# Tail of the pipeline: the last pair brought onto the steady schedule, operand sums made one chunk at a time, and the final stores and `vt` copies re-divided

A Trainium2 kernel in raw Bass, reviewed for correctness before it was run.

## The reference

~~~python
import numpy as np
import jax
import jax.numpy as jnp
def _softmax(x, axis=-1):
    return jax.nn.softmax(x, axis=axis)
def _gelu(x):
    return jax.nn.gelu(x, approximate=True)
def _silu(x):
    return jax.nn.silu(x)
def _sigmoid(x):
    return jax.nn.sigmoid(x)
def _layernorm(x, axis=-1, eps=1e-05):
    m = jnp.mean(x, axis=axis, keepdims=True)
    v = jnp.var(x, axis=axis, keepdims=True)
    return (x - m) / jnp.sqrt(v + eps)
def _scatter_add(tgt, idx, src, axis=0):
    return tgt.at[idx].add(src)
def _segment_sum(src, seg, n):
    return jax.ops.segment_sum(src, seg, n)
kernel_name = 'mk_adaln_ffn_d1_seqx_r4_418668'
def setup_inputs(seed: int=0):
    np.random.seed(seed)
    _w = jnp.asarray
    def _rec_inputs():
        import jax
        import jax.numpy as jnp
        _rk = jax.random.key(seed)
        x = -0.000125 + 0.9999 * jax.random.normal(jax.random.fold_in(_rk, 1), (32, 64, 1024), jnp.float32)
        _lenS = 64 - jax.random.randint(jax.random.fold_in(_rk, 7), (32,), 0, max(1, 64 // 4) + 1, jnp.int32)
        _lenS2 = 64 - jax.random.randint(jax.random.fold_in(_rk, 8), (32,), 0, max(1, 64 // 4) + 1, jnp.int32)
        itok_B_0_7 = jax.random.randint(jax.random.fold_in(_rk, 11), (32,), 0, 8, jnp.int32)
        return (x, itok_B_0_7)
    x, itok_B_0_7 = _rec_inputs()
    def _L0_cond_setup():
        import jax, jax.numpy as jnp
        import numpy as np
        TOP_K = 2
        LANG_BIAS = 5.0
        SCALING = 32.0 / 16.0
        LANGUAGE_PAD_ID = -1
        key = jax.random.key(seed)
        ks = jax.random.split(key, 6)
        B, T, D, O, E, R = (4, 512, 1024, 1024, 8, 16)
        x = jax.random.normal(ks[0], (B, T, D), dtype=jnp.float32)
        language_ids = jax.random.randint(ks[1], (B,), 0, E).astype(jnp.int64)
        W = jax.random.normal(ks[2], (O, D), dtype=jnp.float32) * (1.0 / np.sqrt(D))
        Wr = jax.random.normal(ks[3], (E, D), dtype=jnp.float32) * (1.0 / np.sqrt(D))
        A = jax.random.normal(ks[4], (E, R, D), dtype=jnp.float32) * (1.0 / np.sqrt(D))
        Bm = jax.random.normal(ks[5], (O, R), dtype=jnp.float32) * 0.0
        Bm = jnp.broadcast_to(Bm, (E, O, R)) + jax.random.normal(ks[5], (E, O, R), dtype=jnp.float32) * 0.02
        return {'x': x, 'language_ids': language_ids, 'W': W, 'Wr': Wr, 'A': A, 'B': Bm}
    _L0_cond_all = _L0_cond_setup()
    _L0_cond_in = {k: v for k, v in _L0_cond_all.items() if k in ('W', 'Wr', 'A', 'B')}
    del _L0_cond_all
    def _L0_ffn_setup():
        import jax, jax.numpy as jnp
        import numpy as np
        SCALE = 16.0 / 8.0
        key = jax.random.key(seed)
        ks = jax.random.split(key, 6)
        B, S, IN, OUT, E, R = (4, 512, 1024, 1024, 4, 8)
        x = jax.random.normal(ks[0], (B, S, IN), dtype=jnp.float32)
        W = jax.random.normal(ks[1], (OUT, IN), dtype=jnp.float32) * 0.02
        b = jax.random.normal(ks[2], (OUT,), dtype=jnp.float32) * 0.02
        A = jax.random.normal(ks[3], (E, R, IN), dtype=jnp.float32) * 0.02
        Bm = jax.random.normal(ks[4], (E, OUT, R), dtype=jnp.float32) * 0.02
        Wr = jax.random.normal(ks[5], (E, IN), dtype=jnp.float32) * 0.02
        return {'x': x, 'W': W, 'b': b, 'A': A, 'Bm': Bm, 'Wr': Wr}
    _L0_ffn_all = _L0_ffn_setup()
    _L0_ffn_in = {k: v for k, v in _L0_ffn_all.items() if k in ('W', 'b', 'A', 'Bm', 'Wr')}
    del _L0_ffn_all
    return {'x': x, 'itok_B_0_7': itok_B_0_7, 'L0_cond_W': _L0_cond_in['W'], 'L0_cond_Wr': _L0_cond_in['Wr'], 'L0_cond_A': _L0_cond_in['A'], 'L0_cond_B': _L0_cond_in['B'], 'L0_ffn_W': _L0_ffn_in['W'], 'L0_ffn_b': _L0_ffn_in['b'], 'L0_ffn_A': _L0_ffn_in['A'], 'L0_ffn_Bm': _L0_ffn_in['Bm'], 'L0_ffn_Wr': _L0_ffn_in['Wr']}
def reference(x, itok_B_0_7, L0_cond_W, L0_cond_Wr, L0_cond_A, L0_cond_B, L0_ffn_W, L0_ffn_b, L0_ffn_A, L0_ffn_Bm, L0_ffn_Wr):
    import jax
    import jax.numpy as jnp
    def _L0_cond_ref(x, language_ids, W, Wr, A, B):
        import jax, jax.numpy as jnp
        import numpy as np
        TOP_K = 2
        LANG_BIAS = 5.0
        SCALING = 32.0 / 16.0
        LANGUAGE_PAD_ID = -1
        base = jnp.einsum('btd,od->bto', x, W)
        E = Wr.shape[0]
        logits = jnp.einsum('btd,ed->bte', x.astype(jnp.float32), Wr.astype(jnp.float32))
        expert_targets = language_ids
        valid = expert_targets >= 0
        tgt = jnp.where(valid, expert_targets, 0)
        bias = jax.nn.one_hot(tgt, E, dtype=logits.dtype) * LANG_BIAS
        bias = jnp.where(valid[:, None], bias, 0.0)
        logits = logits + bias[:, None, :]
        topw, topi = jax.lax.top_k(logits, TOP_K)
        weights = jax.nn.softmax(topw, axis=-1)
        gates = jnp.sum(jax.nn.one_hot(topi, E, dtype=weights.dtype) * weights[..., None], axis=-2)
        gates = gates.astype(x.dtype)
        h = jnp.einsum('btd,erd->bter', x, A)
        lora_out = jnp.einsum('bter,bte,eor->bto', h, gates, B)
        return base + SCALING * lora_out
    def _L0_ffn_ref(x, W, b, A, Bm, Wr):
        import jax, jax.numpy as jnp
        import numpy as np
        SCALE = 16.0 / 8.0
        base_out = jnp.einsum('bsi,oi->bso', x, W) + b
        gates = jax.nn.softmax(jnp.einsum('bsi,ei->bse', x, Wr), axis=-1)
        proj_r = jnp.einsum('bsi,eri->bser', x, A)
        lora_out = jnp.einsum('bser,eor->bseo', proj_r, Bm)
        lora_mix = jnp.einsum('bse,bseo->bso', gates * SCALE, lora_out)
        return base_out + lora_mix
    x = x + _L0_ffn_ref(_L0_cond_ref(x, itok_B_0_7, L0_cond_W, L0_cond_Wr, L0_cond_A, L0_cond_B), L0_ffn_W, L0_ffn_b, L0_ffn_A, L0_ffn_Bm, L0_ffn_Wr)
    return x
_drawn_inputs = setup_inputs
def setup_inputs(seed=0):
    import zlib
    import numpy as np
    out = dict(_drawn_inputs(seed))
    spreads = {}
    factors = {'L0_cond_Wr': 6.978, 'L0_ffn_b': 3.315, 'L0_ffn_Wr': 3.433}
    for name, (base, spread) in spreads.items():
        noise = np.random.default_rng([zlib.crc32(name.encode()), seed]).standard_normal(out[name].shape)
        drawn = base * np.exp(spread * noise) if base else spread * noise
        out[name] = jnp.asarray(drawn.astype(out[name].dtype))
    for name, factor in factors.items():
        out[name] = (out[name] * factor).astype(out[name].dtype)
    return out
~~~

## The kernel before

This version passed the check below.

Parts that the change does not touch are left out, as marked.

~~~python
import concourse.bass as bass
from concourse import mybir
from contextlib import ExitStack
def adaln_ffn_kernel(nc, part_2, part_1, part_3, part_4, tokens, gate_proj, mix_rows, language, out):
    F32 = mybir.dt.float32
    F32R = mybir.dt.float32r
    I32 = mybir.dt.int32
    U32 = mybir.dt.uint32
    ALU = mybir.AluOpType
    ACT = mybir.ActivationFunctionType
    AX = mybir.AxisListType
    P = 128
    BANK = 512
    D = out.shape[1]
    KC = D // P
    HALF = KC // 2
    TILES = out.shape[0] // P
    PAIRS = TILES // 2
    E1 = 8
    ER1 = gate_proj.shape[2] - E1
    R1 = ER1 // E1
    E2 = 4
    MIX = mix_rows.shape[0]
# ... lines 24 to 26 left out
    LANG_BIAS = 5.0
    HB = part_4.shape[2]
    HZ = D // 2
    HSEC = HB - HZ
    ROWS_A = HALF * P
    MCOLS = 2 * HB
    WIDE = 354
    HTAIL = HB - WIDE
    ZT = HZ - WIDE
    GH = (ER1 + E1) // 2
    NARROW = GH + HTAIL
    GATE_AT = WIDE - GH
    SEC_AT = GH + ZT
    STORED = 3 * P
    CUT = (0, 2 * P, HB)
    WARM_UP = 7
    STEPS_F = 7 * HALF
    RING = 6
# ... lines 45 to 49 left out
    S_MADE = {S2: 2, S1: 2, S3: 3, S4: 4}
    S_NO_FIRST = {S2: 1, S1: 2, S3: 3, S4: 4}
    S_NO = {S2: 1, S3: 2, S1: 3, S4: 4}
    BANK_A, BANK_B, BANK_C, BANK_D, BANK_T, BANK_U, BANK_WARM = 3, 0, 1, 2, 4, 7, 7
    BANK_NA, BANK_NB, BANK_NC = 6, 7, 4
    FIRST_BANK = (0, 0, 1, 1)
    SECOND_BANK = (2, 3, 6, 7)
    RT_BANK = 4
    ctx = ExitStack()
    with ctx:
        def sb(name, shape, dt=F32):
            return ctx.enter_context(nc.sbuf_tensor(name, shape, dt))
        def sem(name):
            return ctx.enter_context(nc.semaphore(name))
# ... lines 64 to 68 left out
        with nc.sbuf_tensor("c_plain", [P, 4, HALF, HB], F32) as c_plain:
# ... lines 70 to 95 left out
        with nc.sbuf_tensor("bt_high", [P, KC, P], F32R) as bt_high, \
                nc.sbuf_tensor("bt_low", [P, KC, P], F32R) as bt_low:
            pass
        stage = sb("stage", [P, 2, D])
        IN_W = ROWS_A + P + HB
        with nc.sbuf_tensor("in_1", [P, HALF, IN_W], F32) as in_1, \
                nc.sbuf_tensor("in_2", [P, HALF, IN_W], F32) as in_2, \
                nc.sbuf_tensor("in_3", [P, HALF, 2 * ROWS_A + HB], F32) as in_3, \
                nc.sbuf_tensor("in_4", [P, HALF, HB], F32) as in_4, \
                nc.sbuf_tensor("a_sum", [P, HALF, ROWS_A], F32) as a_sum, \
                nc.sbuf_tensor("a_high", [P, RING, ROWS_A], F32R) as a_high, \
                nc.sbuf_tensor("a_low", [P, RING, ROWS_A], F32R) as a_low, \
                nc.sbuf_tensor("b_high", [P, RING, HB], F32R) as b_high, \
                nc.sbuf_tensor("b_low", [P, RING, HB], F32R) as b_low:
# ... lines 110 to 135 left out
        sums = ctx.enter_context(nc.psum_tensor("sums", [P, 8, BANK], F32))
# ... lines 137 to 149 left out
        A_OF = {Q_P2: a12, Q_P1: a11, Q_P5: s1, Q_P3: s4, Q_P6: s2, Q_P7: s3, Q_P4: a22}
        B_OF = {Q_P2: b21, Q_P1: b11, Q_P5: t1, Q_P3: b22, Q_P6: t2, Q_P7: t3, Q_P4: t4}
        LOW_RANK = {Q_P2: HALF, Q_P1: 0, Q_P5: 0, Q_P3: HALF}
# ... lines 153 to 162 left out
        TN_ORDER = (T1, T3, T2, T4)
# ... lines 164 to 267 left out
        ut_low_ready = sem("ut_low_ready")
        y_small_ready = sem("y_small_ready")
        neg_max_ready = sem("neg_max_ready")
        y_exp_ready = sem("y_exp_ready")
        v_turned = sem("v_turned")
        v_rounded = sem("v_rounded")
        vt_ready = sem("vt_ready")
        tails_done = sem("tails_done")
        a_done = sem("a_done")
        b_done = sem("b_done")
        c_done = sem("c_done")
        d_done = sem("d_done")
        tails_out = sem("tails_out")
# ... lines 281 to 297 left out
        def tail_of_tile(t, a, b):
            return sums[:, BANK_T + t, 0:2 * NARROW].rearrange("p (h c) -> p h c", h=2)[:, :, a:b]
        def z_of(t, a, b):
            return t.rearrange("p (h c) -> p h c", h=2)[:, :, a:b]
        rows_tail = rows[:, :, :].rearrange("p t (h c) -> p t h c", h=2)[:, :, :, WIDE:HZ]
# ... lines 303 to 342 left out
        def sync_program(sp):
# ... lines 344 to 351 left out
            for k in range(HALF):
                sp.dma_start(in_4[:, k, :], part_4[k]).then_inc(here_4[k], 16)
            sp.dma_start(gate_in, gate_proj.rearrange("p k c -> p (k c)")).then_inc(gate_here, 16)
            sp.dma_start(mix_in, mix_rows).then_inc(mix_here, 16)
            sp.dma_start(lang_i[:, :], language).then_inc(lang_here, 16)
            for odd in range(2):
                sp.dma_start(rows[:, odd, :], tokens[odd]).then_inc(x_here[odd], 16)
            def load_pair(j):
                sp.wait_ge(s_made, 4 * j)
# ... lines 361 to 363 left out
            def store(j):
                sp.wait_ge(tails_out, j + 1)
                sp.wait_ge(a_out, j + 1)
                sp.wait_ge(c_out, j + 1)
                sp.dma_start(out[bass.ds(2 * j * P, P), :], rows[:, 0, :]).then_inc(stored[0], 16)
                sp.wait_ge(b_out, j + 1)
                sp.wait_ge(d_out, j + 1)
                sp.dma_start(out[bass.ds((2 * j + 1) * P, P), :], rows[:, 1, :]).then_inc(stored[1], 16)
            def store_last(j):
                def block_out(t, h):
                    at = stored_at(h)
                    return sp.dma_start(out[(2 * j + t) * P:(2 * j + t + 1) * P, at], rows[:, t, at])
                def tail_out(t):
                    return sp.dma_start(z_of(out[(2 * j + t) * P:(2 * j + t + 1) * P, :], STORED, HZ),
                                        z_of(rows[:, t, :], STORED, HZ))
                sp.wait_ge(tails_out, j + 1)
                tail_out(0).then_inc(stored[0], 16)
                tail_out(1).then_inc(stored[1], 16)
                sp.wait_ge(d_out, j + 1)
                block_out(1, 1).then_inc(stored[1], 16)
                sp.wait_ge(b_out, j + 1)
                block_out(1, 0).then_inc(stored[1], 16)
                sp.wait_ge(c_out, j + 1)
                block_out(0, 1).then_inc(stored[0], 16)
            sp.wait_ge(s_split, 4)
            load_pair(1)
# ... lines 390 to 417 left out
        def scalar_program(act):
# ... lines 419 to 548 left out
            def pair(j, first=False, second=False, last=False):
# ... lines 550 to 568 left out
                if not first:
                    act.wait_ge(stored[1], 16 * j)
                act.wait_ge(p1_done, j + 1)
                copy(rows[:, 1, wide_at(0)], bank(BANK_A)).then_inc(r1_read, 1)
                if first:
                    act.wait_ge(t4_made, 1)
                    round_t(T4, C11)
                if steady and not last:
                    round_next(j + 1, S2, p6_done)
                if steady and not last:
                    act.wait_ge(p2_done, j + 1)
                    round_x(j + 1, 0)
                if steady and not last:
                    act.wait_ge(u_half_turned, j - 1)
                    copy(half_of(ut_high, 0), ut_plain_half(0)).then_inc(ut_half_high, 1)
                act.wait_ge(u_turned, j + 1)
                if steady and not last:
                    copy(half_of(ut_high, 1), ut_plain_half(1)).then_inc(ut_high_ready, 1)
                else:
                    copy(ut_high[:, :, :], ut_psum).then_inc(ut_high_ready, 1)
                if second:
                    round_tn(T4, t4n_made)
                    round_next(j + 1, S2, p6_done)
# ... lines 592 to 594 left out
                                               bias=neg_max[:, t:t + 1], accum_out=y_sum[:, t:t + 1])
                ins.then_inc(y_exp_ready, 1)
                if not steady:
                    act.wait_ge(p2_done, j + 1)
                    round_x(j + 1, 0)
                act.wait_ge(v_turned, j + 1)
                copy(vt[2 * ER2:3 * ER2, :, :], vt_plain[0:ER2, :, :])
                copy(vt[0:ER2, :, :], vt_plain[0:ER2, :, :]).then_inc(v_rounded, 1)
                if not first and not last:
                    round_next(j + 1, S3, p7_done)
                if not steady:
                    if not first:
                        act.wait_ge(stored[0], 16 * j)
                    act.wait_ge(tails_done, j + 1)
                    copy(rows_tail, tails(GH, SEC_AT)).then_inc(tails_copied, 1)
# ... lines 610 to 612 left out
                if not first:
                    act.wait_ge(stored[0], 16 * j)
                act.wait_ge(a_done, j + 1)
                copy(rows[:, 0, wide_at(0)], bank(BANK_A)).then_inc(a_out, 1)
                if first:
                    round_next(j + 1, S2, p6_done)
# ... lines 619 to 623 left out
            with act.Fori(2, PAIRS - 1) as j:
                pair(j)
            pair(PAIRS - 1, last=True)
            act.wait_ge(a_out, PAIRS)
            act.wait_ge(tails_out, PAIRS)
            act.dma_start(out[(TILES - 2) * P:(TILES - 1) * P, stored_at(0)], rows[:, 0, stored_at(0)])\
                .then_inc(stored_a, 16)
        def vector_program(dve):
            dve.wait_ge(ident_made, 2)
            nc.vector.tensor_scalar(vt[3 * ER2:MIX, :, :], ident[3 * ER2:MIX, :].unsqueeze(1).to_broadcast([2, 2, P]),
                                    0.0, 1.0, ALU.mult, ALU.add).then_inc(ones_made, 1)
            def low_part(dst, src, high):
                return nc.vector.tensor_tensor(dst, src, as_f32(high), ALU.subtract)
            def minus(dst, a, b):
                return nc.vector.tensor_tensor(dst, a, b, ALU.subtract)
            dve.wait_ge(here_2_first[1], 16)
            nc.vector.tensor_copy(b_high[:, 0, 0:CUT[1]], b21[:, 0, 0:CUT[1]]).then_inc(first_b_high, 1)
            dve.wait_ge(first_high, 1)
            low_part(a_low[:, 0, 2 * P:ROWS_A], a12[:, 0, 2 * P:ROWS_A], a_high[:, 0, 2 * P:ROWS_A])\
                .then_inc(first_low, 1)
            dve.wait_ge(first_b_high, 1)
            low_part(b_low[:, 0, 0:CUT[1]], b21[:, 0, 0:CUT[1]], b_high[:, 0, 0:CUT[1]]).then_inc(first_low, 1)
            dve.wait_ge(first_high, 2)
            low_part(a_low[:, 0, 0:2 * P], a12[:, 0, 0:2 * P], a_high[:, 0, 0:2 * P]).then_inc(first_low, 1)
            dve.wait_ge(first_high, 3)
            low_part(b_low[:, 0, CUT[1]:HB], b21[:, 0, CUT[1]:HB], b_high[:, 0, CUT[1]:HB]).then_inc(first_low, 1)
            dve.wait_ge(first_high, 4)
            low_part(bt_low[:, HALF, :], low_rank_in[Q_P2][:, 0, :], bt_high[:, HALF, :]).then_inc(op_split, 1)
            def split_step(n):
# ... lines 653 to 658 left out
                dve.wait_ge(op_b_high, n - 1)
                low_part(b_low[:, n % RING, :], B_OF[q][:, k, :], b_high[:, n % RING, :]).then_inc(op_split, 1)
            def add_identity(c):
                diagonal = c_plain[:, c, :, :].rearrange("p k c -> p (k c)")
# ... lines 663 to 666 left out
            def make_s1_t1(k):
                dve.wait_ge(here_3[k], 16)
                nc.vector.tensor_tensor(s1[:, k, :], a21[:, k, :], a22[:, k, :], ALU.add).then_inc(f_s1, 1)
                minus(t1[:, k, :], b12[:, k, :], b11[:, k, :]).then_inc(f_t1, 1)
            def make_s2(k):
                dve.wait_ge(f_s1, k + 1)
                minus(s2[:, k, :], s1[:, k, :], a11[:, k, :]).then_inc(f_s2, 1)
            def make_s4(k, n=1):
                dve.wait_ge(f_s2, k + n)
                minus(s4[:, k:k + n, :], a12[:, k:k + n, :], s2[:, k:k + n, :]).then_inc(f_s4, n)
            def make_t2(k, n=1):
                for i in range(k, k + n):
                    dve.wait_ge(here_4[i], 16)
                dve.wait_ge(f_t1, k + n)
                minus(t2[:, k:k + n, :], b22[:, k:k + n, :], t1[:, k:k + n, :]).then_inc(f_t2, n)
            def make_s3():
                dve.wait_ge(f_s1, HALF)
                minus(s3, a11, a21).then_inc(f_s3, HALF)
            def make_t3():
                dve.wait_ge(f_t1, HALF)
                minus(t3, b22, b12).then_inc(f_t3, HALF)
            def make_t4():
                dve.wait_ge(f_t2, HALF)
                minus(t4, b21, t2).then_inc(f_t4, HALF)
            def add_out(q, c, lower, onto):
                if lower:
                    dve.wait_ge(stepped, (q + 1) * HALF)
                else:
                    dve.wait_ge(upper_done, q + 1)
                for p in range(2):
# ... lines 697 to 702 left out
            def split_s(j, n, plain=s_plain, no=S_NO):
                dve.wait_ge(s_rounded, 4 * j + no[n])
                low_part(s_low[:, n, :, :], plain[:, n, :, :], s_high[:, n, :, :]).then_inc(s_split, 1)
            TAIL_ORDER = (C11, C12, C22, C21)
            def add_s(j, n, plain, x=stage):
# ... lines 708 to 725 left out
            MADE = (S1, S2, S3, S4)
# ... lines 727 to 729 left out
            def split_block(n, c):
                dve.wait_ge(cw_rounded, n + 1)
                low_part(cw_low[n][:, :, :], wide_of(c), cw_high[n][:, :, :]).then_inc(cw_split, 1)
            def split_t(n, c):
                dve.wait_ge(t_rounded, n + 1)
                low_part(t_low[n][:, :, :], wide_of(c), t_high[n][:, :, :]).then_inc(t_split, 1)
            def make_t(dst, a, b, made):
                minus(wide_of(dst), wide_of(a), wide_of(b)).then_inc(made, 1)
            dve.wait_ge(here_2[1], 16)
            nc.vector.tensor_copy(b_high[:, 1, :], b21[:, 1, :]).then_inc(second_b_high, 1)
            dve.wait_ge(second_b_high, 1)
            low_part(b_low[:, 1, :], b21[:, 1, :], b_high[:, 1, :]).then_inc(second_b_low, 1)
            dve.wait_ge(op_a_high, 1)
            low_part(a_low[:, 1, :], a12[:, 1, :], a_high[:, 1, :])
# ... lines 744 to 752 left out
            split_step(10)
            for k in range(3):
                make_s2(k)
            make_s4(0)
            split_step(11)
            make_s2(3)
            make_s4(1, 3)
            make_t2(0)
            dve.wait_ge(rt_read, 1)
            dve.wait_ge(stepped, (Q_P1 + 1) * HALF)
            nc.vector.tensor_tensor(c0_sum[:, 0:CUT[1]], rt_sums(0), c0_sum[:, 0:CUT[1]], ALU.add).then_inc(c0_added, 1)
            nc.vector.tensor_tensor(c0_sum[:, CUT[1]:HB], rt_sums(1), c0_sum[:, CUT[1]:HB], ALU.add)\
                .then_inc(c0_added, 1)
            make_t2(1)
            dve.wait_ge(c0_rounded, 1)
            low_part(c0_low[:, 0, :], c0_sum, c0_high[:, 0, :]).then_inc(c0_split, 1)
            split_step(12)
            make_t2(2, 2)
            split_step(13)
            make_s3()
            dve.wait_ge(gate_high, 1)
            low_part(ct_low[:, :, :, 0:GH], gate_in.rearrange("p (k h c) -> p k h c", k=KC, h=2),
                     ct_high[:, :, :, 0:GH]).then_inc(gate_split, 1)
            split_step(14)
            dve.wait_ge(copied_out, 4 * (Q_P1 + 1))
            nc.vector.tensor_tensor(c_plain[:, C11, :, :], c_plain[:, C11, :, :], c_plain[:, C21, :, :], ALU.add)\
# ... lines 779 to 782 left out
            dve.wait_ge(mask_made, 4)
            nc.vector.tensor_scalar(mix_in, mix_in, mix_is_low[0:MIX, 0:1], None, ALU.mult).then_inc(mix_masked, 1)
            dve.wait_ge(mix_masked, 1)
            nc.vector.scalar_tensor_tensor(out=mix[:, :], in0=as_f32(mix[:, :]), scalar=mix_sign[0:MIX, 0:1],
                                           in1=mix_in, op0=ALU.mult, op1=ALU.add).then_inc(mix_split, 1)
            split_step(15)
            make_t3()
            dve.wait_ge(lang_here, 16)
            dve.wait_ge(expert_made, 1)
            nc.vector.tensor_copy(lang_f[:, :], lang_i[:, :]).then_inc(vec, 1)
            dve.wait_ge(vec, 1)
            nc.vector.tensor_tensor(lang_bias[:, :, :], lang_f[:, :].unsqueeze(2).to_broadcast([P, TILES, E1]),
                                    expert_no[:, :].unsqueeze(1).to_broadcast([P, TILES, E1]),
                                    ALU.is_equal).then_inc(vec, 1)
            dve.wait_ge(vec, 2)
            nc.vector.tensor_scalar(lang_bias[:, :, :], lang_bias[:, :, :], LANG_BIAS, None, ALU.mult)\
                .then_inc(vec, 1)
            VEC_START = 3
            split_tail(C11)
            split_step(16)
            make_t4()
            for n in range(17, 20):
                split_step(n)
            dve.wait_ge(copied_out, 4 * (Q_P5 + 1))
            add_identity(C22).then_inc(ident_added, 1)
            dve.wait_ge(stepped, (Q_P3 + 1) * HALF)
            for n in MADE:
# ... lines 810 to 849 left out
            def make_tn(dst, a, b, made):
                minus(narrow_of(dst), narrow_of(a), narrow_of(b)).then_inc(made, 1)
            def split_tn(n):
                dve.wait_ge(tn_rounded, TN_ORDER.index(n) + 1)
                low_part(tn_low[n], narrow_of(C12 if n == T3 else C11), tn_high[n]).then_inc(tn_split, 1)
            def add_sums(dst, n, onto):
                return nc.vector.tensor_tensor(dst, n, onto, ALU.add)
            STEPS = 10
            BLOCK = 32
            def turn_u(j):
                dve.wait_ge(u_ready, j + 1)
                for h in range(2):
                    for q in range(h * P // BLOCK // 2, (h + 1) * P // BLOCK // 2):
                        rows_at = slice(q * BLOCK, (q + 1) * BLOCK)
                        for i in range(P // BLOCK):
                            at = slice(i * BLOCK, (i + 1) * BLOCK)
                            ins = nc.vector.transpose(ut_plain_at(at, q * BLOCK, BLOCK), u[rows_at, :, at])
                    ins.then_inc((u_half_turned, u_turned)[h], 1)
            def pair(j, first=False, second=False, last=False):
                steady = not first and not second
                turning = steady and not last
                base = STEPS * j + VEC_START
                step = [0]
                def link(ins):
                    step[0] += 1
                    ins.then_inc(vec, 1)
                    dve.wait_ge(vec, base + step[0])
# ... lines 877 to 939 left out
                HE = E1 // 2
# ... lines 941 to 950 left out
                if first:
                    split_block(B21, C21)
                def add_u3():
                    if not first:
                        dve.wait_ge(stored[1], 16 * j)
                    dve.wait_ge(p7_done, j + 1)
                    add_sums(rows[:, 1, wide_at(1)], bank(BANK_B), rows[:, 1, wide_at(0)]).then_inc(u3_read, 1)
                def add_r22():
                    dve.wait_ge(u3_read, j + 1)
                    dve.wait_ge(p5_done, j + 1)
                    add_sums(rows[:, 1, wide_at(1)], bank(BANK_C), rows[:, 1, wide_at(1)]).then_inc(r22_read, 1)
                if not first:
                    dve.wait_ge(stored[0], 16 * j)
                dve.wait_ge(r1_read, j + 1)
                dve.wait_ge(p6_done, j + 1)
                add_sums(rows[:, 0, wide_at(1)], bank(BANK_B), rows[:, 1, wide_at(0)]).then_inc(u2_read, 1)
                if turning:
                    turn_u(j)
                    dve.wait_ge(ut_half_high, j - 1)
                    low_part(half_of(ut_low, 0), ut_plain_half(0), half_of(ut_high, 0))
                dve.wait_ge(ut_high_ready, j + 1)
                if turning:
                    low_part(half_of(ut_low, 1), ut_plain_half(1), half_of(ut_high, 1)).then_inc(ut_low_ready, 1)
                else:
                    low_part(ut_low[:, :, :], ut_psum, ut_high[:, :, :]).then_inc(ut_low_ready, 1)
                if turning:
                    add_u3()
                    add_r22()
                if first:
                    split_t(T4, C11)
                if second:
                    split_tn(T2)
                    make_tn(C11, C21, C11, t4n_made)
                    next_s(S1)
                    next_s(S2)
                    next_s(S3)
                if last:
                    add_u3()
                dve.wait_ge(y_small_ready, j + 1)
                sec_halves = sec[:, :, :].rearrange("p t (h c) -> p t h c", h=2)
                if steady:
                    link(add_sums(sec_halves, tails(SEC_AT, NARROW), narrow[:, :, :, SEC_AT:NARROW]))
                else:
                    link(nc.vector.tensor_copy(sec_halves, tails(SEC_AT, NARROW)))
                nc.vector.tensor_reduce(neg_max[:, :], sec[:, :, 0:E2], AX.X, ALU.max,
                                        negate=True).then_inc(neg_max_ready, 1)
                if second or turning:
                    next_s(S4)
                dve.wait_ge(y_exp_ready, j + 1)
                link(nc.vector.tensor_scalar(y_half[:, :], y_sum[:, :], 0.5, None, ALU.mult))
                link(nc.vector.reciprocal(y_scale[:, :], y_half[:, :]))
                for t in range(2):
                    ins = nc.vector.scalar_tensor_tensor(
# ... lines 1004 to 1008 left out
                if not steady:
                    add_u3()
                for q in range(P // BLOCK):
                    a = slice(q * BLOCK, (q + 1) * BLOCK)
                    ins = nc.vector.transpose(vt_plain[:, :, a], v[a, :, :])
                ins.then_inc(v_turned, 1)
                if turning:
                    split_s(j + 1, S2)
                if last:
                    add_r22()
                dve.wait_ge(v_rounded, j + 1)
                low_part(vt[ER2:2 * ER2, :, :], vt_plain[:, :, :], vt[0:ER2, :, :]).then_inc(vt_ready, 1)
                if not steady:
                    add_r22()
                if second:
                    split_tn(T4)
# ... lines 1025 to 1041 left out
                    next_s(S4)
                dve.wait_ge(r22_read, j + 1)
                dve.wait_ge(d_done, j + 1)
                add_sums(rows[:, 1, wide_at(1)], bank(BANK_D), rows[:, 1, wide_at(1)]).then_inc(d_out, 1)
                dve.wait_ge(b_done, j + 1)
                add_sums(rows[:, 1, wide_at(0)], bank(BANK_B), rows[:, 1, wide_at(0)]).then_inc(b_out, 1)
                if turning:
                    split_s(j + 1, S3)
                if not last:
                    split_x(j + 1, 1)
                if first:
                    split_s(j + 1, S2)
                    split_s(j + 1, S3)
                dve.wait_ge(c_done, j + 1)
                add_sums(rows[:, 0, wide_at(1)], bank(BANK_C), rows[:, 0, wide_at(1)]).then_inc(c_out, 1)
                assert step[0] == STEPS, step
            pair(0, first=True)
# ... lines 1059 to 1062 left out
        def tensor_program(pe):
            def mm(out_, lhs, rhs, start=False, stop=False):
                return nc.tensor.matmul(out_, lhs, rhs, start=start, stop=stop, skip_group_check=True)
            def pe_loop(start, end):
                return nc.Fori(start, end, engines=(mybir.EngineType.PE,), hint_back_edge=True)
            HH, HL, LH = range(3)
# ... lines 1069 to 1072 left out
            BEGINS = (Q_P2, Q_P1, Q_P6)
            RT_BEGINS = (Q_P2, Q_P1)
# ... lines 1075 to 1122 left out
            for n in range(2, STEPS_F):
# ... lines 1124 to 1137 left out
                if q in LOW_RANK:
                    if k == 0 and q in (Q_P1, Q_P5):
                        pe.wait_ge(*((rt_read, 1) if q == Q_P1 else (c0_added, 2)))
                    last = low_rank_product(n)
                last.then_inc(stepped, 1)
            pe.wait_ge(gate_split, 1)
            pe.wait_ge(mix_split, 1)
            pe.wait_ge(c0_split, 2)
            def tail(odd, chunks):
                for k in chunks:
                    for kind in (HH, HL, LH):
                        lhs = (st_high, st_high, st_low)[kind]
                        rhs = (ct_high, ct_low, ct_high)[kind]
                        last = mm(tail_of_tile(odd, 0, NARROW), lhs[:, odd, k, :], rhs[:, k, :, :],
                                  start=k == 0 and kind == HH, stop=k == KC - 1 and kind == LH)
                return last
            def wide(n, a_high, a_low, a_at, b_high, b_low, fresh):
                for k in range(HALF):
                    for kind in (HH, HL, LH):
                        lhs = (a_high, a_high, a_low)[kind]
                        rhs = (b_high, b_low, b_high)[kind]
                        last = mm(bank(n), lhs[:, a_at[0], a_at[1] + k, :], rhs[:, k, :],
                                  start=fresh and k == 0 and kind == HH, stop=k == HALF - 1 and kind == LH)
                return last
            def of_x(n, odd, h, b_high, b_low, fresh):
                return wide(n, st_high, st_low, (odd, h * HALF), b_high, b_low, fresh)
            def of_s(n, s, b_high, b_low, fresh):
                return wide(n, s_high, s_low, (s, 0), b_high, b_low, fresh)
            def narrow_product(n, a_high, a_low, a_at, b_high, b_low, fresh):
                for k in range(HALF):
                    for kind in (HH, HL, LH):
                        lhs = (a_high, a_high, a_low)[kind]
                        rhs = (b_high, b_low, b_high)[kind]
                        last = mm(narrow_bank(n), lhs[:, a_at[0], a_at[1] + k, :], rhs[:, k, :],
                                  start=fresh and k == 0 and kind == HH, stop=k == HALF - 1 and kind == LH)
                return last
            def narrow_of_x(n, odd, h, b_high, b_low, fresh):
                return narrow_product(n, st_high, st_low, (odd, h * HALF), b_high, b_low, fresh)
            def narrow_of_s(n, s, b_high, b_low, fresh):
                return narrow_product(n, s_high, s_low, (s, 0), b_high, b_low, fresh)
            def lora(n, t, h, fresh=False):
                for i, (lhs, rhs) in enumerate(((ut_high, c0_high), (ut_high, c0_low), (ut_low, c0_high))):
                    last = mm(bank(n), lhs[:, t, :], rhs[:, h, 0:WIDE], start=fresh and i == 0)
                return last
            def lora_tail(t, fresh):
                for i, (lhs, rhs) in enumerate(((ut_high, c0_high), (ut_high, c0_low), (ut_low, c0_high))):
                    last = mm(tail_of_tile(t, GH, NARROW), lhs[:, t, :], rhs[:, :, WIDE:HB], start=fresh and i == 0)
                return last
            def mixed(n, t, h):
                return mm(bank(n), vt[:, t, :], mix[:, wide_at(h)])
            def mixed_tails(j):
                pe.wait_ge(vt_ready, j + 1)
                for t in range(2):
                    last = mm(tail_of_tile(t, GH, SEC_AT), vt[:, t, :], z_of(mix[:, :], WIDE, HZ))
                last.then_inc(tails_done, 1)
            def product_5(j, first=False):
                if first:
                    pe.wait_ge(t_split, T1 + 1)
                pe.wait_ge(s_split, 4 * j + (S_NO_FIRST if first else S_NO)[S1])
                if not first:
                    pe.wait_ge(c_out, j)
                of_s(BANK_C, S1, t_high[T1], t_low[T1], True).then_inc(p5_done, 1)
            def narrow_products(j):
                pe.wait_ge(x_split[0], j + 1)
# ... lines 1202 to 1204 left out
                pe.wait_ge(r1n_read, j - 1)
                narrow_of_x(BANK_NA, 0, 1, cn_high[B21], cn_low[B21], False).then_inc(p2n_done, 1)
                pe.wait_ge(u2n_read, j - 1)
                pe.wait_ge(s_split, 4 * j + S_NO[S3])
                narrow_of_s(BANK_NB, S3, tn_high[T3], tn_low[T3], False).then_inc(p7n_done, 1)
                pe.wait_ge(tails_out, j)
                pe.wait_ge(s_split, 4 * j + S_NO[S1])
                narrow_of_s(BANK_NC, S1, tn_high[T1], tn_low[T1], True).then_inc(p5n_done, 1)
                pe.wait_ge(u3n_read, j - 1)
                narrow_of_x(BANK_NB, 1, 1, tn_high[T4], tn_low[T4], False).then_inc(p4n_done, 1)
                pe.wait_ge(s_split, 4 * j + S_NO[S4])
                pe.wait_ge(r22n_read, j - 1)
                narrow_of_s(BANK_NC, S4, cn_high[B22], cn_low[B22], False).then_inc(p3n_done, 1)
            def product_3(j):
                pe.wait_ge(s_split, 4 * j + 4)
                pe.wait_ge(r22_read, j + 1)
                of_s(BANK_C, S4, cw_high[B22], cw_low[B22], False).then_inc(p3_done, 1)
            def pair(j, first=False, second=False, last=False):
                steady = not first and not second
                turning = steady and not last
                s_no = S_NO_FIRST if first else S_NO
                if steady:
                    narrow_products(j)
                elif first:
                    pe.wait_ge(x_split[0], 1)
                    pe.wait_ge(ct_split, 2)
# ... lines 1231 to 1245 left out
                else:
                    pe.wait_ge(a_out, j)
                of_x(BANK_A, 0, 0, cw_high[B11], cw_low[B11], True).then_inc(p1_done, 1)
                if first:
                    pe.wait_ge(t_split, T2 + 1)
                pe.wait_ge(s_split, 4 * j + s_no[S2])
                if not first:
                    pe.wait_ge(b_out, j)
                of_s(BANK_B, S2, t_high[T2], t_low[T2], True).then_inc(p6_done, 1)
                if first:
                    product_5(j, first=True)
                def turn_u():
                    pe.wait_ge(u_ready, j + 1)
                    for t in range(2):
# ... lines 1260 to 1266 left out
                if not steady:
                    turn_u()
                pe.wait_ge(r1_read, j + 1)
                if first:
                    pe.wait_ge(cw_split, B21 + 1)
                of_x(BANK_A, 0, 1, cw_high[B21], cw_low[B21], False).then_inc(p2_done, 1)
                if last:
                    turn_u()
                if not steady:
                    small_y()
                if first:
                    pe.wait_ge(t_split, T3 + 1)
                pe.wait_ge(s_split, 4 * j + s_no[S3])
                pe.wait_ge(u2_read, j + 1)
                of_s(BANK_B, S3, t_high[T3], t_low[T3], False).then_inc(p7_done, 1)
                if turning:
                    product_5(j)
                if steady:
                    small_y()
                lora(BANK_A, 0, 0)
                if second or last:
                    product_5(j)
                if not first:
                    pe.wait_ge(d_out, j)
                lora(BANK_D, 1, 1, fresh=True)
                if first:
                    pe.wait_ge(t_split, T4 + 1)
                pe.wait_ge(u3_read, j + 1)
                of_x(BANK_B, 1, 1, t_high[T4], t_low[T4], False).then_inc(p4_done, 1)
                if turning:
                    lora(BANK_B, 1, 0)
                    product_3(j)
                    mixed_tails(j)
                elif last:
                    mixed_tails(j)
                    lora(BANK_B, 1, 0)
                else:
                    lora(BANK_B, 1, 0)
                    mixed_tails(j)
                mixed(BANK_A, 0, 0).then_inc(a_done, 1)
                mixed(BANK_D, 1, 1).then_inc(d_done, 1)
                mixed(BANK_B, 1, 0).then_inc(b_done, 1)
                if not turning:
                    product_3(j)
                lora(BANK_C, 0, 1)
                mixed(BANK_C, 0, 1).then_inc(c_done, 1)
            pair(0, first=True)
            pair(1, second=True)
            with pe_loop(2, PAIRS - 1) as j:
                pair(j)
            pair(PAIRS - 1, last=True)
        sync_program(nc.sync)
        gpsimd_program(nc.gpsimd)
        scalar_program(nc.scalar)
        vector_program(nc.vector)
        tensor_program(nc.tensor)
        def last_stores(sp):
            sp.wait_ge(stored_a, 16)
            sp.wait_ge(stored[0], 16 * (PAIRS + 1))
            sp.wait_ge(stored[1], 16 * (PAIRS + 2))
        last_stores(nc.sync)
def kernel(**inputs):
    import numpy as np
    import concourse.bacc as bacc
    from concourse.bass_utils import run_bass_kernel_spmd
    P = 128
    x = np.asarray(inputs["x"])
    batch, seq, D = x.shape
    KC = D // P
    H = D // 2
# ... lines 1337 to 1344 left out
    b_t = B.transpose(1, 0, 2).reshape(D, -1)
    def chunks(*parts):
        return np.concatenate(parts, axis=1).reshape(H // P, P, -1)
    def turned(block):
# ... lines 1349 to 1364 left out
    args = [nc.dram_tensor(n, a.shape, mybir.dt.from_np(a.dtype), kind="ExternalInput").ap()
            for n, a in arrays.items()]
    out = nc.dram_tensor("out", (tokens, D), mybir.dt.float32, kind="ExternalOutput").ap()
# ... lines 1368 to 1371 left out
~~~

## The change

The change lets the last pair run the same path as the steady pairs: VectorE does the `u` transposes, products 5 and 3 come earlier, and product 3 is cut in two halves around the mixed tails. The start-up sums `s3`, `s4`, `t2`, `t3` and `t4` are made and signalled chunk by chunk, so that rounding can begin sooner. ScalarE writes the `vt` rows that VectorE waits for first and signals the repeated rows through a new semaphore, `v_again`. One of the final tail stores moves from the sync queue to the ScalarE queue.

~~~diff
--- before.py
+++ after.py
@@ -270,8 +270,9 @@
         neg_max_ready = sem("neg_max_ready")
         y_exp_ready = sem("y_exp_ready")
         v_turned = sem("v_turned")
         v_rounded = sem("v_rounded")
+        v_again = sem("v_again")
         vt_ready = sem("vt_ready")
         tails_done = sem("tails_done")
         a_done = sem("a_done")
         b_done = sem("b_done")
@@ -372,14 +373,11 @@
             def store_last(j):
                 def block_out(t, h):
                     at = stored_at(h)
                     return sp.dma_start(out[(2 * j + t) * P:(2 * j + t + 1) * P, at], rows[:, t, at])
-                def tail_out(t):
-                    return sp.dma_start(z_of(out[(2 * j + t) * P:(2 * j + t + 1) * P, :], STORED, HZ),
-                                        z_of(rows[:, t, :], STORED, HZ))
                 sp.wait_ge(tails_out, j + 1)
-                tail_out(0).then_inc(stored[0], 16)
-                tail_out(1).then_inc(stored[1], 16)
+                sp.dma_start(z_of(out[2 * j * P:(2 * j + 1) * P, :], STORED, HZ),
+                             z_of(rows[:, 0, :], STORED, HZ)).then_inc(stored[0], 16)
                 sp.wait_ge(d_out, j + 1)
                 block_out(1, 1).then_inc(stored[1], 16)
                 sp.wait_ge(b_out, j + 1)
                 block_out(1, 0).then_inc(stored[1], 16)
@@ -577,13 +575,13 @@
                     round_next(j + 1, S2, p6_done)
                 if steady and not last:
                     act.wait_ge(p2_done, j + 1)
                     round_x(j + 1, 0)
-                if steady and not last:
+                if steady:
                     act.wait_ge(u_half_turned, j - 1)
                     copy(half_of(ut_high, 0), ut_plain_half(0)).then_inc(ut_half_high, 1)
                 act.wait_ge(u_turned, j + 1)
-                if steady and not last:
+                if steady:
                     copy(half_of(ut_high, 1), ut_plain_half(1)).then_inc(ut_high_ready, 1)
                 else:
                     copy(ut_high[:, :, :], ut_psum).then_inc(ut_high_ready, 1)
                 if second:
@@ -597,10 +595,10 @@
                 if not steady:
                     act.wait_ge(p2_done, j + 1)
                     round_x(j + 1, 0)
                 act.wait_ge(v_turned, j + 1)
-                copy(vt[2 * ER2:3 * ER2, :, :], vt_plain[0:ER2, :, :])
                 copy(vt[0:ER2, :, :], vt_plain[0:ER2, :, :]).then_inc(v_rounded, 1)
+                copy(vt[2 * ER2:3 * ER2, :, :], vt_plain[0:ER2, :, :]).then_inc(v_again, 1)
                 if not first and not last:
                     round_next(j + 1, S3, p7_done)
                 if not steady:
                     if not first:
@@ -626,8 +624,10 @@
             pair(PAIRS - 1, last=True)
             act.wait_ge(a_out, PAIRS)
             act.wait_ge(tails_out, PAIRS)
             act.dma_start(out[(TILES - 2) * P:(TILES - 1) * P, stored_at(0)], rows[:, 0, stored_at(0)])\
+                .then_inc(stored_a, 16)
+            act.dma_start(z_of(out[(TILES - 1) * P:TILES * P, :], STORED, HZ), z_of(rows[:, 1, :], STORED, HZ))\
                 .then_inc(stored_a, 16)
         def vector_program(dve):
             dve.wait_ge(ident_made, 2)
             nc.vector.tensor_scalar(vt[3 * ER2:MIX, :, :], ident[3 * ER2:MIX, :].unsqueeze(1).to_broadcast([2, 2, P]),
@@ -670,25 +670,25 @@
                 minus(t1[:, k, :], b12[:, k, :], b11[:, k, :]).then_inc(f_t1, 1)
             def make_s2(k):
                 dve.wait_ge(f_s1, k + 1)
                 minus(s2[:, k, :], s1[:, k, :], a11[:, k, :]).then_inc(f_s2, 1)
-            def make_s4(k, n=1):
-                dve.wait_ge(f_s2, k + n)
-                minus(s4[:, k:k + n, :], a12[:, k:k + n, :], s2[:, k:k + n, :]).then_inc(f_s4, n)
-            def make_t2(k, n=1):
-                for i in range(k, k + n):
-                    dve.wait_ge(here_4[i], 16)
-                dve.wait_ge(f_t1, k + n)
-                minus(t2[:, k:k + n, :], b22[:, k:k + n, :], t1[:, k:k + n, :]).then_inc(f_t2, n)
-            def make_s3():
-                dve.wait_ge(f_s1, HALF)
-                minus(s3, a11, a21).then_inc(f_s3, HALF)
-            def make_t3():
-                dve.wait_ge(f_t1, HALF)
-                minus(t3, b22, b12).then_inc(f_t3, HALF)
-            def make_t4():
-                dve.wait_ge(f_t2, HALF)
-                minus(t4, b21, t2).then_inc(f_t4, HALF)
+            def make_s4(k):
+                dve.wait_ge(f_s2, k + 1)
+                minus(s4[:, k, :], a12[:, k, :], s2[:, k, :]).then_inc(f_s4, 1)
+            def make_t2(k):
+                dve.wait_ge(here_4[k], 16)
+                dve.wait_ge(f_t1, k + 1)
+                minus(t2[:, k, :], b22[:, k, :], t1[:, k, :]).then_inc(f_t2, 1)
+            def make_s3(k):
+                dve.wait_ge(f_s1, k + 1)
+                minus(s3[:, k, :], a11[:, k, :], a21[:, k, :]).then_inc(f_s3, 1)
+            def make_t3(k):
+                dve.wait_ge(here_4[k], 16)
+                dve.wait_ge(f_t1, k + 1)
+                minus(t3[:, k, :], b22[:, k, :], b12[:, k, :]).then_inc(f_t3, 1)
+            def make_t4(k):
+                dve.wait_ge(f_t2, k + 1)
+                minus(t4[:, k, :], b21[:, k, :], t2[:, k, :]).then_inc(f_t4, 1)
             def add_out(q, c, lower, onto):
                 if lower:
                     dve.wait_ge(stepped, (q + 1) * HALF)
                 else:
@@ -755,9 +755,10 @@
                 make_s2(k)
             make_s4(0)
             split_step(11)
             make_s2(3)
-            make_s4(1, 3)
+            for k in range(1, HALF):
+                make_s4(k)
             make_t2(0)
             dve.wait_ge(rt_read, 1)
             dve.wait_ge(stepped, (Q_P1 + 1) * HALF)
             nc.vector.tensor_tensor(c0_sum[:, 0:CUT[1]], rt_sums(0), c0_sum[:, 0:CUT[1]], ALU.add).then_inc(c0_added, 1)
@@ -766,11 +767,13 @@
             make_t2(1)
             dve.wait_ge(c0_rounded, 1)
             low_part(c0_low[:, 0, :], c0_sum, c0_high[:, 0, :]).then_inc(c0_split, 1)
             split_step(12)
-            make_t2(2, 2)
+            make_t2(2)
+            make_t2(3)
             split_step(13)
-            make_s3()
+            for k in range(HALF):
+                make_s3(k)
             dve.wait_ge(gate_high, 1)
             low_part(ct_low[:, :, :, 0:GH], gate_in.rearrange("p (k h c) -> p k h c", k=KC, h=2),
                      ct_high[:, :, :, 0:GH]).then_inc(gate_split, 1)
             split_step(14)
@@ -785,9 +788,10 @@
             dve.wait_ge(mix_masked, 1)
             nc.vector.scalar_tensor_tensor(out=mix[:, :], in0=as_f32(mix[:, :]), scalar=mix_sign[0:MIX, 0:1],
                                            in1=mix_in, op0=ALU.mult, op1=ALU.add).then_inc(mix_split, 1)
             split_step(15)
-            make_t3()
+            for k in range(HALF):
+                make_t3(k)
             dve.wait_ge(lang_here, 16)
             dve.wait_ge(expert_made, 1)
             nc.vector.tensor_copy(lang_f[:, :], lang_i[:, :]).then_inc(vec, 1)
             dve.wait_ge(vec, 1)
@@ -799,9 +803,10 @@
                 .then_inc(vec, 1)
             VEC_START = 3
             split_tail(C11)
             split_step(16)
-            make_t4()
+            for k in range(HALF):
+                make_t4(k)
             for n in range(17, 20):
                 split_step(n)
             dve.wait_ge(copied_out, 4 * (Q_P5 + 1))
             add_identity(C22).then_inc(ident_added, 1)
@@ -866,9 +871,8 @@
                             ins = nc.vector.transpose(ut_plain_at(at, q * BLOCK, BLOCK), u[rows_at, :, at])
                     ins.then_inc((u_half_turned, u_turned)[h], 1)
             def pair(j, first=False, second=False, last=False):
                 steady = not first and not second
-                turning = steady and not last
                 base = STEPS * j + VEC_START
                 step = [0]
                 def link(ins):
                     step[0] += 1
@@ -963,18 +967,18 @@
                     dve.wait_ge(stored[0], 16 * j)
                 dve.wait_ge(r1_read, j + 1)
                 dve.wait_ge(p6_done, j + 1)
                 add_sums(rows[:, 0, wide_at(1)], bank(BANK_B), rows[:, 1, wide_at(0)]).then_inc(u2_read, 1)
-                if turning:
+                if steady:
                     turn_u(j)
                     dve.wait_ge(ut_half_high, j - 1)
                     low_part(half_of(ut_low, 0), ut_plain_half(0), half_of(ut_high, 0))
                 dve.wait_ge(ut_high_ready, j + 1)
-                if turning:
+                if steady:
                     low_part(half_of(ut_low, 1), ut_plain_half(1), half_of(ut_high, 1)).then_inc(ut_low_ready, 1)
                 else:
                     low_part(ut_low[:, :, :], ut_psum, ut_high[:, :, :]).then_inc(ut_low_ready, 1)
-                if turning:
+                if steady:
                     add_u3()
                     add_r22()
                 if first:
                     split_t(T4, C11)
@@ -983,19 +987,17 @@
                     make_tn(C11, C21, C11, t4n_made)
                     next_s(S1)
                     next_s(S2)
                     next_s(S3)
-                if last:
-                    add_u3()
                 dve.wait_ge(y_small_ready, j + 1)
                 sec_halves = sec[:, :, :].rearrange("p t (h c) -> p t h c", h=2)
                 if steady:
                     link(add_sums(sec_halves, tails(SEC_AT, NARROW), narrow[:, :, :, SEC_AT:NARROW]))
                 else:
                     link(nc.vector.tensor_copy(sec_halves, tails(SEC_AT, NARROW)))
                 nc.vector.tensor_reduce(neg_max[:, :], sec[:, :, 0:E2], AX.X, ALU.max,
                                         negate=True).then_inc(neg_max_ready, 1)
-                if second or turning:
+                if not first:
                     next_s(S4)
                 dve.wait_ge(y_exp_ready, j + 1)
                 link(nc.vector.tensor_scalar(y_half[:, :], y_sum[:, :], 0.5, None, ALU.mult))
                 link(nc.vector.reciprocal(y_scale[:, :], y_half[:, :]))
@@ -1011,12 +1013,10 @@
                 for q in range(P // BLOCK):
                     a = slice(q * BLOCK, (q + 1) * BLOCK)
                     ins = nc.vector.transpose(vt_plain[:, :, a], v[a, :, :])
                 ins.then_inc(v_turned, 1)
-                if turning:
+                if steady and not last:
                     split_s(j + 1, S2)
-                if last:
-                    add_r22()
                 dve.wait_ge(v_rounded, j + 1)
                 low_part(vt[ER2:2 * ER2, :, :], vt_plain[:, :, :], vt[0:ER2, :, :]).then_inc(vt_ready, 1)
                 if not steady:
                     add_r22()
@@ -1044,9 +1044,9 @@
                 dve.wait_ge(d_done, j + 1)
                 add_sums(rows[:, 1, wide_at(1)], bank(BANK_D), rows[:, 1, wide_at(1)]).then_inc(d_out, 1)
                 dve.wait_ge(b_done, j + 1)
                 add_sums(rows[:, 1, wide_at(0)], bank(BANK_B), rows[:, 1, wide_at(0)]).then_inc(b_out, 1)
-                if turning:
+                if steady and not last:
                     split_s(j + 1, S3)
                 if not last:
                     split_x(j + 1, 1)
                 if first:
@@ -1150,20 +1150,20 @@
                         rhs = (ct_high, ct_low, ct_high)[kind]
                         last = mm(tail_of_tile(odd, 0, NARROW), lhs[:, odd, k, :], rhs[:, k, :, :],
                                   start=k == 0 and kind == HH, stop=k == KC - 1 and kind == LH)
                 return last
-            def wide(n, a_high, a_low, a_at, b_high, b_low, fresh):
-                for k in range(HALF):
+            def wide(n, a_high, a_low, a_at, b_high, b_low, fresh, chunks=range(HALF)):
+                for k in chunks:
                     for kind in (HH, HL, LH):
                         lhs = (a_high, a_high, a_low)[kind]
                         rhs = (b_high, b_low, b_high)[kind]
                         last = mm(bank(n), lhs[:, a_at[0], a_at[1] + k, :], rhs[:, k, :],
                                   start=fresh and k == 0 and kind == HH, stop=k == HALF - 1 and kind == LH)
                 return last
             def of_x(n, odd, h, b_high, b_low, fresh):
                 return wide(n, st_high, st_low, (odd, h * HALF), b_high, b_low, fresh)
-            def of_s(n, s, b_high, b_low, fresh):
-                return wide(n, s_high, s_low, (s, 0), b_high, b_low, fresh)
+            def of_s(n, s, b_high, b_low, fresh, chunks=range(HALF)):
+                return wide(n, s_high, s_low, (s, 0), b_high, b_low, fresh, chunks)
             def narrow_product(n, a_high, a_low, a_at, b_high, b_low, fresh):
                 for k in range(HALF):
                     for kind in (HH, HL, LH):
                         lhs = (a_high, a_high, a_low)[kind]
@@ -1186,8 +1186,9 @@
             def mixed(n, t, h):
                 return mm(bank(n), vt[:, t, :], mix[:, wide_at(h)])
             def mixed_tails(j):
                 pe.wait_ge(vt_ready, j + 1)
+                pe.wait_ge(v_again, j + 1)
                 for t in range(2):
                     last = mm(tail_of_tile(t, GH, SEC_AT), vt[:, t, :], z_of(mix[:, :], WIDE, HZ))
                 last.then_inc(tails_done, 1)
             def product_5(j, first=False):
@@ -1214,15 +1215,14 @@
                 narrow_of_x(BANK_NB, 1, 1, tn_high[T4], tn_low[T4], False).then_inc(p4n_done, 1)
                 pe.wait_ge(s_split, 4 * j + S_NO[S4])
                 pe.wait_ge(r22n_read, j - 1)
                 narrow_of_s(BANK_NC, S4, cn_high[B22], cn_low[B22], False).then_inc(p3n_done, 1)
-            def product_3(j):
+            def product_3(j, chunks=range(HALF)):
                 pe.wait_ge(s_split, 4 * j + 4)
                 pe.wait_ge(r22_read, j + 1)
-                of_s(BANK_C, S4, cw_high[B22], cw_low[B22], False).then_inc(p3_done, 1)
+                return of_s(BANK_C, S4, cw_high[B22], cw_low[B22], False, chunks)
             def pair(j, first=False, second=False, last=False):
                 steady = not first and not second
-                turning = steady and not last
                 s_no = S_NO_FIRST if first else S_NO
                 if steady:
                     narrow_products(j)
                 elif first:
@@ -1269,46 +1269,41 @@
                 pe.wait_ge(r1_read, j + 1)
                 if first:
                     pe.wait_ge(cw_split, B21 + 1)
                 of_x(BANK_A, 0, 1, cw_high[B21], cw_low[B21], False).then_inc(p2_done, 1)
-                if last:
-                    turn_u()
                 if not steady:
                     small_y()
                 if first:
                     pe.wait_ge(t_split, T3 + 1)
                 pe.wait_ge(s_split, 4 * j + s_no[S3])
                 pe.wait_ge(u2_read, j + 1)
                 of_s(BANK_B, S3, t_high[T3], t_low[T3], False).then_inc(p7_done, 1)
-                if turning:
+                if steady:
                     product_5(j)
-                if steady:
                     small_y()
                 lora(BANK_A, 0, 0)
-                if second or last:
+                if second:
                     product_5(j)
                 if not first:
                     pe.wait_ge(d_out, j)
                 lora(BANK_D, 1, 1, fresh=True)
                 if first:
                     pe.wait_ge(t_split, T4 + 1)
                 pe.wait_ge(u3_read, j + 1)
                 of_x(BANK_B, 1, 1, t_high[T4], t_low[T4], False).then_inc(p4_done, 1)
-                if turning:
-                    lora(BANK_B, 1, 0)
-                    product_3(j)
-                    mixed_tails(j)
-                elif last:
-                    mixed_tails(j)
-                    lora(BANK_B, 1, 0)
-                else:
-                    lora(BANK_B, 1, 0)
-                    mixed_tails(j)
+                lora(BANK_B, 1, 0)
+                if last:
+                    product_3(j, range(HALF // 2))
+                elif steady:
+                    product_3(j).then_inc(p3_done, 1)
+                mixed_tails(j)
                 mixed(BANK_A, 0, 0).then_inc(a_done, 1)
                 mixed(BANK_D, 1, 1).then_inc(d_done, 1)
                 mixed(BANK_B, 1, 0).then_inc(b_done, 1)
-                if not turning:
-                    product_3(j)
+                if last:
+                    product_3(j, range(HALF // 2, HALF)).then_inc(p3_done, 1)
+                elif not steady:
+                    product_3(j).then_inc(p3_done, 1)
                 lora(BANK_C, 0, 1)
                 mixed(BANK_C, 0, 1).then_inc(c_done, 1)
             pair(0, first=True)
             pair(1, second=True)
@@ -1320,11 +1315,11 @@
         scalar_program(nc.scalar)
         vector_program(nc.vector)
         tensor_program(nc.tensor)
         def last_stores(sp):
-            sp.wait_ge(stored_a, 16)
+            sp.wait_ge(stored_a, 32)
             sp.wait_ge(stored[0], 16 * (PAIRS + 1))
-            sp.wait_ge(stored[1], 16 * (PAIRS + 2))
+            sp.wait_ge(stored[1], 16 * (PAIRS + 1))
         last_stores(nc.sync)
 def kernel(**inputs):
     import numpy as np
     import concourse.bacc as bacc
~~~

## The check

The check is the build for the chip, then a run in the instruction-level simulator with its race detector on. The run must end, and the outputs must be finite and agree with the reference within bounds. The ways it can end:

A. it passes
B. a data race: two accesses to the same memory (SBUF, PSUM or DRAM) that nothing orders, a PSUM bank conflict among them
C. a semaphore race: a wait that different increments can meet, or an increment or clear that is not ordered with a wait and can change what the wait sees
D. deadlock or hang: instructions wait on each other for ever, whether the build finds the cycle, the simulator stops, or the run times out
E. NaN or inf turns up in an output or on the way
F. wrong values: finite, but they differ from the reference by more than the check allows
G. a read of memory that was never written or still holds another tile's data, or an access out of bounds
H. the build refuses the kernel: no space, an operand or instruction that the hardware rules do not allow, or a check of the builder such as low-precision accumulation
I. the chip stops the program with an error

## The review, before the run

The output is 2048 × 1024, so TILES = 16 and PAIRS = 8, with the last pair at j = 7.

**`vt` and `vt_plain`.** ER2 is 32. ScalarE writes `vt` partitions 0–31 (`v_rounded`) and then 64–95 (`v_again`), while VectorE writes 32–63, so the writes are disjoint.
- PE's first reader is `mixed_tails`, which now waits on both `vt_ready` and `v_again`. Every `mixed(...)` follows it in program order. Both copies are unconditional, so `v_again` is j+1 after pair j.
- The second copy may still read `vt_plain` after VectorE has passed `v_rounded`. VectorE's next write to `vt_plain` comes after its wait on `d_done`. PE raises that only after its `v_again` wait, so the write-after-read is ordered.
- VectorE and ScalarE may now read `vt_plain` together. That is harmless in SBUF and would be a bank collision in PSUM. Its allocation is not shown. The name sits beside a separate `ut_psum`, and the tensor is indexed directly, which points to SBUF.

**`u` turning in the last pair.**
- PE's extra `turn_u()` is gone and VectorE's runs under `if steady`, so `u_turned` gets 2 increments from PE and 6 from VectorE, 8 in all.
- `u_half_turned` and `ut_half_high` are raised for j = 2..7, giving 6 = j−1 at j = 7. ScalarE's conditions changed to match.
- Rewriting `ut_high` is safe because VectorE passed `c_done` of the previous pair before turning.

**Order in the last pair.**
- PE runs P1, P6, P2, P7, `product_5`, `small_y`, both loras, P4, lora B, half of product 3, then the tails.
- VectorE runs u2, turn, `add_u3` (needs P7), `add_r22` (needs P5), then waits on `y_small_ready`. P5 precedes `small_y`, so there is no cycle.
- Product 3 needs `s_split` ≥ 32, which `narrow_products` already required. It also needs `r22_read`, raised before VectorE enters the softmax part.
- `add_u3` and `add_r22` each run once.

**Bank C.** P5 starts it after `c_out`. The two product 3 halves cover chunks 0–1 and 2–3 with `fresh` False, so nothing clears the bits between them. The intervening matmuls write banks 4, 5, 3, 2 and 0. `p3_done` still rises once per pair.

**Chunked sums.** `f_s4`, `f_t2`, `f_s3`, `f_t3` and `f_t4` still total 4. Each wait asks for k+1 of an earlier VectorE result. `make_t3` and `make_t4` read the same operands as before, and `here_4[k]` was already waited on.

**Stores.**
- `stored[0]`: 7 + 2 DMAs = 144 = 16·9.
- `stored[1]`: 7 + 2 = 144, matching the new wait.
- `stored_a`: 2 DMAs = 32, matching.
- The moved tail reads columns 384–511 of each half, inside the 354–511 that the tails write. ScalarE has waited on `tails_out`.

**Numerics.** The products and high/low splits are the same. Only the summation order in bank C moves.

**Least trusted place.** `if second or turning: next_s(S4)` became `if not first: next_s(S4)`. The old condition excluded the last pair and the new one includes it. The body of `next_s` is not shown. If it calls `add_s(j + 1, ...)` unguarded, pair 7 would prepare pair 8, for which no rows are loaded, and VectorE would probably wait for ever.

The surrounding edits argue for a guard inside `next_s`:
- The neighbouring `split_s(j + 1, ...)` calls, which name j+1 openly, were rewritten to `steady and not last`, while this one was deliberately widened.
- The steady calls for S1–S3 lie in unshown lines that the diff leaves alone. They therefore never used `turning`, although that name was defined at the top of `pair`.

A `not last` test inside the closure fits both facts, but it remains an inference.

One more semaphore is a small build risk.

Chances: A 68%, B 7%, C 3%, D 15%, E 1%, F 2%, G 2%, H 2%, I 0%.

Forecast: A.

## The result

The version passed the check. It also gave the right result on a Trainium2 chip.

## Why

The pass confirms a change that moves waits and increments together. The counts below use TILES = 16 and PAIRS = 8, so the last pair is j = 7.

**`vt` rows.** Before, `v_rounded` sat on the second ScalarE copy and so covered both. Now it sits on the copy to rows 0–31, and the copy to rows 64–95 raises `v_again`. VectorE's `low_part(vt[ER2:2 * ER2, ...])` reads only rows 0–31, so `v_rounded` is enough for it. PE reads all of `vt[:, t, :]`, and `mixed_tails` gained `pe.wait_ge(v_again, j + 1)`. In every branch `mixed_tails` comes before the `mixed` calls. Without that line, nothing would order PE's read of rows 64–95 after ScalarE's write.

The next write of `vt_plain` is ordered too. VectorE waits on `d_done` before it leaves the pair, and PE raises `d_done` after its `v_again` wait.

**Turning `u` in the last pair.** PE's `if last: turn_u()` was removed, and VectorE's turn moved from `turning` to `steady`. `u_turned` therefore gets two increments from PE (j = 0, 1) and six from VectorE (j = 2 to 7). That makes the 8 that `u_turned, j + 1` asks for. `u_half_turned` and `ut_half_high` each reach 6 = j − 1. Had the PE call stayed, two engines would have raised `u_turned` for j = 7, and either could have met the wait.

**Order in the last pair.** In PE's program `product_5(j)` stands before `small_y()`. In VectorE's program `add_u3()` and `add_r22()` stand before the wait on `y_small_ready`. VectorE needs products 7 and 5, and PE has issued both before `small_y`. Product 3 then waits on `r22_read`, which VectorE raises before its softmax part. None of these waits points back.

**Bank C.** Product 3 runs as chunks 0–1 and chunks 2–3 with `fresh` False. Between the halves PE writes banks 4, 5, 3, 2 and 0, never bank 1. No first matmul clears the bits of bank C after product 5. A start flag on the second half would have dropped the partial sum. The order of additions inside bank C is the same as before: product 5, product 3, the low-rank term, the mixed term.

**Chunked sums.** Each of `f_s3`, `f_s4`, `f_t2`, `f_t3` and `f_t4` still totals 4. Every operation is elementwise on one chunk, and each waits for a count of k + 1 from an earlier VectorE sum, for example `dve.wait_ge(f_s2, k + 1)`.

**Final stores.** `stored[0]` reaches 7·16 + 2·16 = 144. `stored[1]` also reaches 144, and its wait fell from `PAIRS + 2` to `PAIRS + 1`. Leaving the old 160 would have hung the sync engine. `stored_a` carries two DMAs and is awaited at its full 32. The moved store follows `act.wait_ge(tails_out, PAIRS)`.

**Removing `turning`.** A use of that name in any line that the build reached would have stopped it, so none of those lines kept it.

**Not settled.** `next_s(S4)` is now also called in the last pair. The pass shows the call is harmless there, but the body of `next_s` is left out, so a guard inside it is an inference. The memory of `vt_plain` is also not printed. ScalarE's second copy and VectorE's `low_part` may now read it together, which is harmless in SBUF. The pass agrees with SBUF but does not print it.

## On a chip

The check counts a PSUM bank conflict among its data races, and the version passed it; a simulator pass is still not a run on the chip. The Trainium skill's page "PSUM — Partial Sum Buffer" says that two engines touching one PSUM bank and quadrant at once raise an error and can get wrong data. Here the chip also gave the right result, so no such fault showed in what was run; how many runs that was is not shown.

## The review in hindsight

The forecast was right. The deciding step was following the signals to their totals: `u_turned` 8, `ut_half_high` 6, `stored[0]` and `stored[1]` 144, `stored_a` 32, together with finding that `mixed_tails` waits on both `vt_ready` and `v_again`.

The largest doubt, `next_s(S4)` under `if not first`, was rightly named as the least trusted place. It was weighed against the neighbouring `split_s(j + 1, ...)` calls, which kept `steady and not last`. The result agrees with that reading without showing the body.

This statement was wrong: "Only the summation order in bank C moves." In the old last pair bank C received product 5, product 3, `lora(BANK_C, 0, 1)` and `mixed(BANK_C, 0, 1)`. The new code writes it in the same sequence. Only its place among the work in other banks moved. Listing the `BANK_C` calls in both versions would have shown this, and it would have closed the numerics point more firmly.

## What to carry to other kernels

When a signal is moved from the second of two writes to the first, list every reader and check that each reader of the second write is still ordered after it, and that the next write of that copy's source is too. When a special last trip is folded into the common path, recount each semaphore over all trips and all engines that raise it, including the final waits. When an accumulation is split around other matmuls, list the banks written in between and check that none of them starts afresh in its bank.
